# A change to a kernel

A Trainium2 kernel in raw Bass. Each change is traced through the code before it is run; then its result is given, and at the end why.

## The inputs

From the reference program:

~~~python
kernel_name = 'mk_metaformer_d1_conv_nhwc256_r2_0e5ce5'
~~~

The reference program's inputs, by name, type and shape:

~~~text
x: float32 [1, 192, 192, 128]
L0_conv_l_pair: float32 [1, 192, 192, 128]
L0_conv_protein_pair: float32 [1, 192, 192, 128]
L0_conv_inter_pair: float32 [1, 192, 192, 128]
L0_conv_z_mask: float32 [1, 192, 192]
L0_conv_ln_g: float32 [128]
L0_conv_ln_b: float32 [128]
L0_conv_lnc_g: float32 [64]
L0_conv_lnc_b: float32 [64]
L0_conv_Wg1: float32 [128, 64]
L0_conv_bg1: float32 [64]
L0_conv_Wg2: float32 [128, 64]
L0_conv_bg2: float32 [64]
L0_conv_Wg3: float32 [128, 64]
L0_conv_bg3: float32 [64]
L0_conv_W1: float32 [128, 64]
L0_conv_b1: float32 [64]
L0_conv_W2: float32 [128, 64]
L0_conv_b2: float32 [64]
L0_conv_W3: float32 [128, 64]
L0_conv_b3: float32 [64]
L0_conv_Wend: float32 [128, 128]
L0_conv_bend: float32 [128]
L0_conv_Wsum: float32 [64, 128]
L0_conv_bsum: float32 [128]
L0_ffn_Wr: float32 [128, 8]
L0_ffn_br: float32 [8]
L0_ffn_W1: float32 [8, 128, 256]
L0_ffn_b1: float32 [8, 256]
L0_ffn_W2: float32 [8, 256, 128]
L0_ffn_b2: float32 [8, 128]
L0_ffn_gamma: float32 [128]
L0_ffn_beta: float32 [128]
~~~

## The kernel

This version passes the check below. Parts that the changes do not touch are left out, as marked.

~~~python
from contextlib import ExitStack
import concourse.bass as bass
from concourse import mybir
F32 = mybir.dt.float32
F32R = mybir.dt.float32r
I32 = mybir.dt.int32
ALU = mybir.AluOpType
ACT = mybir.ActivationFunctionType
AX = mybir.AxisListType
P = 128
N = 192
CH = 128
HID = 64
BLOCK_A = 16
HALF_A = BLOCK_A // 2
NBLK = N // BLOCK_A
LOW = BLOCK_A
HIGH = HALF_A
TPB = LOW + HIGH
NB_HIGH = N - P
CC = 8
# ... lines 22 to 27 left out
EPS5 = 1e-5
EPS6 = 1e-6
RSQRT_MAGIC = 0x5F3759DF
CHUNKS = ((0, 8), (8, 16), (16, 24))
# ... lines 32 to 36 left out
class Chain:
    def __init__(self, eng, sem):
        self.eng, self.sem, self.count = eng, sem, 0
    def link(self, ins):
        self.count += 1
        ins.then_inc(self.sem, 1)
        self.eng.wait_ge(self.sem, self.count)
def load_tiles(eng, dst, src, n, sem, tiles=(0, TPB)):
    lo, hi = tiles
    for t in range(lo, min(hi, LOW), HALF_A):
        eng.dma_start(dst[:, t:t + HALF_A, :],
                      src[bass.ds(BLOCK_A * n + t, HALF_A), 0:P, :].rearrange("a b c -> b a c")).then_inc(sem, 16)
# ... lines 49 to 56 left out
LN_STEPS = 17
def ln_step(nc, dve, step, stepped, before, stats, work, channels, mulv, addv, rstd, shift, plus=0.0):
    v = nc.vector
    mean2, m2, diff, sq, var, t = (work[:, k, :] for k in range(6))
    y = rstd
    if step > 0:
        dve.wait_ge(stepped, before + step)
    if step == 0:
        ins = v.tensor_tensor(work[:, 0:2, :].rearrange("p k w -> p w k"), stats[:, :, 1:3], stats[:, :, 4:6], ALU.add)
    elif step == 1:
        ins = v.tensor_tensor(diff, stats[:, :, 1], stats[:, :, 4], ALU.subtract)
    elif step == 2:
        ins = v.scalar_tensor_tensor(sq, diff, 0.25 * mulv, diff, ALU.mult, ALU.mult)
    elif step == 3:
        ins = v.scalar_tensor_tensor(var, m2, mulv / channels, sq, ALU.mult, ALU.add)
    elif step == 4:
        ins = v.tensor_scalar(var, var, addv, None, ALU.add)
    elif step == 5:
        ins = v.tensor_scalar(t.bitcast(I32), var.bitcast(I32), 1, None, ALU.arith_shift_right)
    elif step == 6:
        ins = v.tensor_scalar(y.bitcast(I32), t.bitcast(I32), -1.0, float(RSQRT_MAGIC), ALU.mult, ALU.add)
# ... lines 78 to 85 left out
        ins = v.scalar_tensor_tensor(shift, mean2, -0.5, y, ALU.mult, ALU.mult)
    ins.then_inc(stepped, 1)
KINDS_C = 2
TRI_KIND, X2_KIND = 0, 1
def ln_pair_step(nc, dve, step, stepped, before, stats, work, channels, coefs):
    v = nc.vector
    kinds = [k for k in range(KINDS_C) if channels[k]]
    lo, hi = kinds[0], kinds[-1] + 1
    part = lambda ap: ap[:, lo:hi, :].rearrange("p k w -> p (k w)")
    mean2, m2, diff, sq, var, t = (part(work[:, q]) for q in range(6))
    y, shift = part(coefs[:, 0]), part(coefs[:, 1])
    of = stats[:, lo:hi].rearrange("p k w s -> p (k w) s")
    if step > 0:
        dve.wait_ge(stepped, before + step)
    if step == 0:
        ins = v.tensor_tensor(work[:, 0:2, lo:hi, :].rearrange("p q k w -> p (k w) q"), of[:, :, 1:3], of[:, :, 4:6], ALU.add)
    elif step == 1:
        ins = v.tensor_tensor(diff, of[:, :, 1], of[:, :, 4], ALU.subtract)
    elif step == 2:
        ins = v.scalar_tensor_tensor(sq, diff, 0.25, diff, ALU.mult, ALU.mult)
    elif step == 3:
        for k in kinds:
            ins = v.scalar_tensor_tensor(work[:, 4, k, :], work[:, 1, k, :], 1.0 / channels[k], work[:, 3, k, :], ALU.mult, ALU.add)
    elif step == 4:
        ins = v.tensor_scalar(var, var, EPS5, None, ALU.add)
    elif step == 5:
        ins = v.tensor_scalar(t.bitcast(I32), var.bitcast(I32), 1, None, ALU.arith_shift_right)
    elif step == 6:
        ins = v.tensor_scalar(y.bitcast(I32), t.bitcast(I32), -1.0, float(RSQRT_MAGIC), ALU.mult, ALU.add)
    elif step < 16:
        if step % 3 == 1:
            ins = v.tensor_tensor(t, y, y, ALU.mult)
        elif step % 3 == 2:
            ins = v.scalar_tensor_tensor(t, t, -0.5, var, ALU.mult, ALU.mult)
        else:
            ins = v.scalar_tensor_tensor(y, t, 1.5, y, ALU.add, ALU.mult)
    else:
        ins = v.scalar_tensor_tensor(shift, mean2, -0.5, y, ALU.mult, ALU.mult)
    ins.then_inc(stepped, 1)
def setup_parts(nc, d, s, ctx, ps):
    sb = lambda name, shape, dt=F32: ctx.enter_context(nc.sbuf_tensor(name, shape, dt))
    sem = lambda name: ctx.enter_context(nc.semaphore(name))
# ... lines 128 to 138 left out
    folds_made, folded, zm_turned, own = sem("folds_made"), sem("folded"), sem("zm_turned"), sem("setup_own")
# ... lines 140 to 170 left out
    def vector_first(dve):
# ... lines 172 to 174 left out
        chain = Chain(dve, own)
        v = nc.vector
        chain.link(v.tensor_tensor(ln_b[:], ln_b[:], ln_g[:], ALU.subtract))
        chain.link(v.tensor_tensor(lnc_b[:], lnc_b[:], lnc_g[:], ALU.subtract))
        v.tensor_scalar(fold[:], zeros[:], ln_b[:, 0:1], 1.0 / CH, ALU.add, ALU.mult).then_inc(folds_made, 1)
        v.tensor_scalar(foldc[:], zeros[0:HID, :], lnc_b[0:HID, 0:1], 1.0 / HID, ALU.add, ALU.mult).then_inc(folds_made, 1)
        chain.link(v.tensor_scalar(bias_row[:, 0:512], bias_row[:, 0:512], 1.0 / CH, None, ALU.mult))
        v.tensor_scalar(bias_row[:, 512:640], bias_row[:, 512:640], 1.0 / HID, None, ALU.mult).then_inc(folds_made, 1)
    def vector(dve):
        v = nc.vector
        dve.wait_ge(folded, 1)
        v.scalar_tensor_tensor(s["w_all"][:], w_raw[:], ln_g[:, 0:1], ps[:, 0, :], ALU.mult, ALU.add)
        dve.wait_ge(folded, 2)
        for h in range(2):
            half = slice(HID * h, HID * h + HID)
            v.scalar_tensor_tensor(s["ws2"][half, CH * h:CH * h + CH], ws_raw[half, :], lnc_g[half, 0:1],
                                   ps[half, 1, 0:CH], ALU.mult, ALU.add)
        dve.wait_ge(zm_turned, 3)
        zt = s["mask"][:].rearrange("p (n u) -> p n u", u=TPB)
# ... lines 194 to 213 left out
PASSES = (("x", 3, 2), ("pp", 1, 4), ("lp", 1, 4), ("ip", 1, 4))
GROUPS_A = []
for _s, (_name, _k, _size) in enumerate(PASSES):
    for _g in range(TPB // _size):
        GROUPS_A.append((_s, _g, _g * _size, _size))
NG_A = len(GROUPS_A)
PASS_START = [min(i for i, g in enumerate(GROUPS_A) if g[0] == s_) for s_ in range(len(PASSES))]
PASS_END = [max(i for i, g in enumerate(GROUPS_A) if g[0] == s_) + 1 for s_ in range(len(PASSES))]
STATS_A = [[] for _ in range(NG_A)]
COEFS_A = [[] for _ in range(NG_A)]
def share_out(table, first, per, i, ahead, items):
    for k, item in enumerate(items):
# ... lines 226 to 247 stand in the diff
    y = rstd
    if step > 0:
        dve.wait_ge(stepped, before + step)
    if step == 0:
        ins = v.tensor_tensor(work[:, 0:2, 0:tiles].rearrange("p q w -> p w q"), stats[:, :, 1:3], stats[:, :, 4:6], ALU.add)
    elif step == 1:
        ins = v.tensor_tensor(diff, stats[:, :, 1], stats[:, :, 4], ALU.subtract)
    elif step == 2:
        ins = v.scalar_tensor_tensor(sq, diff, 0.25, diff, ALU.mult, ALU.mult)
# ... lines 257 to 263 stand in the diff
        ins = v.tensor_scalar(y.bitcast(I32), t.bitcast(I32), -1.0, float(RSQRT_MAGIC), ALU.mult, ALU.add)
    elif step < 16:
        if step % 3 == 1:
            ins = v.tensor_tensor(t, y, y, ALU.mult)
        elif step % 3 == 2:
            ins = v.scalar_tensor_tensor(t, t, -0.5, var, ALU.mult, ALU.mult)
        else:
            ins = v.scalar_tensor_tensor(y, t, 1.5, y, ALU.add, ALU.mult)
    elif step == 16:
        ins = v.scalar_tensor_tensor(shift, mean2, -0.5, y, ALU.mult, ALU.mult)
    else:
        v.tensor_scalar(shift, shift, 1.0, None, ALU.add).then_inc(ready, 1)
        return
    ins.then_inc(stepped, 1)
# ... lines 278 to 281 left out
OPERAND_AT = {name: sum(OPERAND_SIZES[:k]) + OPERAND_SIZES[k] - OPERAND for k, name in enumerate(OPERANDS)}
def operand_views(flat):
    return {name: flat[:, sum(OPERAND_SIZES[:k]):sum(OPERAND_SIZES[:k + 1])] for k, name in enumerate(OPERANDS)}
def operand_loads(bufs, d, name, g, a_lo, a_hi):
    lo, hi = CC * a_lo, CC * a_hi
    view = lambda name, rows, g: d[name][rows, bass.ds(g, 1), lo:hi].rearrange("b o c -> b (o c)")
    to = lambda rows=slice(0, P), shift=0: bufs[name][rows, lo + shift:hi + shift]
# ... lines 289 to 296 left out
                        g + NCG * (name == "ab2_low")))]
N_LOADS = 9
def project_phase(nc, d, s):
    with ExitStack() as ctx:
        sb = lambda name, shape, dt=F32: ctx.enter_context(nc.sbuf_tensor(name, shape, dt))
# ... lines 302 to 316 stand in the diff
        ip_prod = sb("ip_prod", [P, 4, 4 * HID])
        low_out = [sb("low_ab", [P, 2 * NCG, LOW * CC]), sb("low_pp", [P, NCG, LOW * CC]), sb("low_lp", [P, NCG, LOW * CC])]
        high_out = [sb("high_ab", [P, 2 * NCG, HIGH * CC]), sb("high_pp", [P, NCG, HIGH * CC]), sb("high_lp", [P, NCG, HIGH * CC])]
# ... lines 320 to 327 stand in the diff
        gated, masked, multiplied = sem("gated"), sem("masked"), sem("multiplied")
        stored = [sem("stored_ab"), sem("stored_pp"), sem("stored_lp")]
        setup = setup_parts(nc, d, s, ctx, psZ[:].rearrange("p a b c -> p (a b) c"))
        setup_sync, setup_scalar, setup_gpsimd, setup_vector_first, setup_vector, setup_tensor, mask_made = setup
        block = ctx.enter_context(nc.Block())
        srcs = [d[name] for name, _, _ in PASSES]
        def ahead(G, step, last):
            if G + step < NG_A:
                return G + step, GROUPS_A[G + step]
            return None if last else (G + step, GROUPS_A[G + step - NG_A])
        def act_share(i, t0):
            return 2 if (i == 1 and t0 < 12) or (i == 3 and t0 == TPB - 4) else 1
        def act_tiles(i, t0, size):
            return list(range(t0, t0 + act_share(i, t0)))
        def pool_tiles(i, t0, size):
            return list(range(t0 + act_share(i, t0), t0 + size))
        def all_blocks(body):
            for n in range(NBLK):
                body(n, n == NBLK - 1)
        @block.sync
        def _(sp):
# ... lines 349 to 352 left out
            def load_third(i, k, n):
                load_tiles(sp, tiles_in[i], srcs[i], n, loaded[i][k], CHUNKS[k])
            for k in range(len(CHUNKS)):
                load_third(0, k, 0)
            setup_sync(sp)
            for i in range(1, len(PASSES)):
                for k in range(len(CHUNKS)):
                    load_third(i, k, 0)
            def body(n, last):
                for i in range(len(PASSES)):
                    if not last:
                        for k in range(len(CHUNKS)):
                            sp.wait_ge(turned, NG_A * n + PASS_START[i] + CHUNKS[k][1] // PASSES[i][2])
                            load_third(i, k, n + 1)
                    else:
                        sp.wait_ge(turned, NG_A * n + PASS_END[i])
                        sp.wait_ge(stored[min(i, 2)], 48 * n)
                        load_operands(OPERANDS[2 * i:2 * i + 2], 0, N - BLOCK_A)
                    if i < 3:
                        sp.wait_ge(multiplied, NG_A * n + PASS_END[i])
                        dst = (d["s_ab"], d["s_pp"], d["s_lp"])[i]
                        sp.dma_start(dst[0:P, :, bass.ds(CC * BLOCK_A * n, CC * BLOCK_A)],
                                     low_out[i][:]).then_inc(stored[i], 16)
                        for h in range(2):
                            sp.dma_start(dst[P:N, :, bass.ds(CC * BLOCK_A * n + CC * HALF_A * h, CC * HALF_A)],
                                         high_out[i][64 * h:64 * h + 64]
                                         ).then_inc(stored[i], 16)
            for n in range(NBLK):
                body(n, n == NBLK - 1)
            for i in range(3):
                sp.wait_ge(stored[i], 48 * NBLK)
            load_operands(OPERANDS, N - BLOCK_A, N)
        def norm(wait, engine_op, sem_out, n, G, which, last):
# ... lines 386 to 395 stand in the diff
            def op(x, r, b):
                return nc.scalar.activation(x, x, ACT.Identity, bias=b, scale=r)
            def copy_turned(n, count, grp):
                i, g, t0, size = grp
                act.wait_ge(turned, NG_A * n + count + 1)
                need(act, projected, NG_A * n + count - 1)
# ... lines 402 to 408 stand in the diff
                    k = PASSES[i][1]
                    act.wait_ge(projected, NG_A * n + G + 1)
                    if i == 0:
                        z = psZ[:, G % 3, :, 3 * HID:6 * HID]
                    else:
                        z = psZ[:, G % 3, 0, :].rearrange("p (t c) -> p t c", t=size)[:, :, HID:2 * HID]
# ... lines 415 to 420 stand in the diff
            copy_turned(0, 0, GROUPS_A[0])
            all_blocks(body)
        @block.gpsimd
        def _(pool):
            def op(x, r, b):
                return nc.gpsimd.tensor_scalar(x, x, r, b, ALU.mult, ALU.add)
            def wait(sem, value):
                wait_by_event(pool, sem, value, pool_passed)
            def times_ab3(n, g):
                pool.wait_ge(multiplied, NG_A * n + AT_IP + g + 1)
                tiles = slice(4 * g, 4 * g + 4)
                nc.gpsimd.tensor_tensor(s["tri"][:, TPB * n + 4 * g:TPB * n + 4 * g + 4, :],
                                        ip_prod[:, g % 4, :].rearrange("p (t c) -> p t c", t=4),
# ... lines 434 to 445 stand in the diff
                        times_ab3(n - 1, g + QG - 2)
            setup_gpsimd(pool)
            for G in (-3, -2, -1):
                norm(wait, op, normed_pool, 0, G, pool_tiles, False)
            pool.wait_ge(mask_made, 1)
            all_blocks(body)
            for g in (QG - 2, QG - 1):
                times_ab3(NBLK - 1, g)
        @block.tensor
        def _(pe):
# ... lines 456 to 459 left out
            def turn(n, count, grp):
                i, g, t0, size = grp
                pe.wait_ge(normed_act, NG_A * n + count + 1)
                pe.wait_ge(normed_pool, NG_A * n + count + 1)
                need(pe, copied, NG_A * n + count - 1)
                for j in range(size):
                    ins = nc.tensor.transpose(psT[:, count % 2, j * P:j * P + P], tiles_in[i][:, t0 + j, :], s["ident"][:])
                ins.then_inc(turned, 1)
            def body(n, last):
                for G, (i, g, t0, size) in enumerate(GROUPS_A):
                    nxt = ahead(G, 1, last)
                    if nxt:
                        turn(n, *nxt)
                    pe.wait_ge(copied, NG_A * n + G + 1)
                    need(pe, multiplied, NG_A * n + G - 2)
                    for j in range(size):
                        out = psZ[:, G % 3, j, 0:6 * HID] if i == 0 else psZ[:, G % 3, 0, j * P:j * P + P]
                        ins = nc.tensor.matmul(out, xT[:, G % 2, j * P:j * P + P], rhs[i], start=True, stop=True)
                    ins.then_inc(projected, 1)
            turn(0, 0, GROUPS_A[0])
            pe.wait_ge(mask_made, 1)
            all_blocks(body)
# ... lines 482 to 516 stand in the diff
                        dve.wait_ge(masked, (TPB // 2) * n + g + 1)
                    else:
                        dve.wait_ge(gated, NG_A * n + G + 1)
                    if g == 0 and i < 3:
                        need(dve, stored[i], 48 * n)
# ... lines 522 to 525 left out
                    if i < 3:
                        buf, a, t = (low_out[i], LOW, t0) if t0 < LOW else (high_out[i], HIGH, t0 - LOW)
                        out = buf[:].rearrange("p g (a c) -> p g a c", a=a)[:, :, t:t + size, :].rearrange("p g a c -> p a g c")
                    gate = sig[:, G % 2, :]
                    if i == 0:
# ... lines 531 to 534 left out
                        v.tensor_tensor(ab3[:, t0:t0 + size, :], z[:, :, 2 * HID:3 * HID], gate[:, :, 2 * HID:3 * HID],
# ... lines 536 to 541 left out
                                            gate.rearrange("p t (g c) -> p t g c", c=CC), ALU.mult).then_inc(multiplied, 1)
                        else:
                            prod = ip_prod[:, g % 4, :].rearrange("p (t c) -> p t c", t=size)
                            v.tensor_tensor(prod, z, gate, ALU.mult).then_inc(multiplied, 1)
            for t in range(TPB):
# ... lines 547 to 553 stand in the diff
            all_blocks(body)
def mix_buffers(s):
    shared = s["shared"]
    X, H = 2 * TPB * CH, 8 * CH
    return (shared[:, 0:X].rearrange("p (r t c) -> p r t c", r=2, t=TPB),
# ... lines 559 to 564 left out
def triangle_phase(nc, d, s):
    with ExitStack() as ctx:
        sb = lambda name, shape, dt=F32: ctx.enter_context(nc.sbuf_tensor(name, shape, dt))
        sem = lambda name: ctx.enter_context(nc.semaphore(name))
# ... lines 569 to 596 left out
        def _(sp):
# ... lines 598 to 603 left out
            for p in range(2):
                for k, ch in enumerate(CHUNKS):
                    load_tiles(sp, mix_buffers(s)[0][:, p], d["x"], p, s["loaded_x"][p][k], ch)
        @block.tensor
        def _(pe):
            ident = s["ident"]
            def turn(Q):
# ... lines 611 to 615 left out
                ends = lambda ap: ap.rearrange("p (e j) -> p e j", e=2)[:, :, P:N]
                for half, a in ((wide, 0), (high, P)):
                    for e in range(2):
                        nc.tensor.transpose(half[:, N * e:N * e + P], row(par, "ab1_low", a, 2 * q + e), ident[:])
                    ins = nc.tensor.transpose(ends(half), row(par, "ab1_high", a, 2 * q), ident[:])
                ins.then_inc(turned, 1)
            turn(0)
            for C in range(HID):
# ... lines 624 to 632 left out
                for k, (sta, mov) in enumerate(steps):
                    nc.tensor.matmul(out[:, 0:N], sta[:, 0:P], mov, start=(k == 0), stop=(k == 2))
                for k, (sta, mov) in enumerate(steps):
# ... lines 636 to 643 left out
        def _(act):
# ... lines 645 to 651 left out
        def _(pool):
# ... lines 653 to 657 left out
        def _(dve):
# ... lines 659 to 663 left out
            def add(tiles, part):
                nc.vector.tensor_tensor(tiles, part, tiles, ALU.add).then_inc(taken, 1)
            pack(0)
            for C in range(HID):
# ... lines 668 to 671 left out
                add(tri[:, :, 0:LOW, C], src[:, 0:N].rearrange("p (n u) -> p n u", u=LOW))
                add(tri[:, :, LOW:TPB, C], src[:, N:N + N // 2].rearrange("p (n u) -> p n u", u=HIGH))
PAIRS = TPB // 2
CHUNK_OF = [k for k, (lo, hi) in enumerate(CHUNKS) for _ in range(lo, hi)]
def mix_phase(nc, d, s):
    with ExitStack() as ctx:
        sb = lambda name, shape, dt=F32: ctx.enter_context(nc.sbuf_tensor(name, shape, dt))
        sem = lambda name: ctx.enter_context(nc.semaphore(name))
        x_in, xh = mix_buffers(s)
        x2 = sb("x2_c", [P, 2, TPB, CH])
        coef_x = sb("coef_x_now", [P, 2, 2, TPB])
        coefs = sb("coefs_c", [P, 2, 2, KINDS_C, TPB])
        coef_t, coef_2 = coefs[:, :, :, TRI_KIND, :], coefs[:, :, :, X2_KIND, :]
        tri_n = sb("tri_n", [P, 4, 2, HID])
        xT, gate, y = sb("xT_c", [P, 2, 3 * P]), sb("end_gate", [P, 2, 2, CH]), sb("y_c", [P, 2, 2, CH])
        stats = sb("stats_c", [P, 2, KINDS_C, TPB, 6])
        stats_t, stats_x = stats[:, :, TRI_KIND], stats[:, :, X2_KIND]
        work = sb("work_c", [P, 6, KINDS_C, TPB])
# ... lines 690 to 692 left out
        chunk_sems = lambda name: [sem(f"{name}_{k}") for k in range(len(CHUNKS))]
        loaded_x = s["loaded_x"]
        stored = [chunk_sems(f"stored_x2{par}") for par in range(2)]
        coefx_ready, normed_act, normed_pool = sem("coefx_ready"), sem("normed_act_c"), sem("normed_pool_c")
# ... lines 697 to 699 left out
        statted_t, statted_x, pool_passed = sem("statted_t"), sem("statted_x"), sem("pool_passed_c")
        stepped, shifted_t, coefst_ready, coefs2_ready = (
# ... lines 702 to 728 left out
        def _(sp):
            def slot(m, par, j):
                n = 2 * m + par
                for k, (lo, hi) in enumerate(CHUNKS):
                    if j == hi // 2 - 1:
                        sp.wait_ge(x2_made, PAIRS * n + hi // 2)
                        sp.dma_start(d["s_x2"][bass.ds(n, 1), :, lo * CH:hi * CH].rearrange("o p c -> (o p) c"),
                                     x2[:, par, lo:hi, :].rearrange("p t c -> p (t c)")).then_inc(stored[par][k], 16)
# ... lines 737 to 739 left out
            for par in range(2):
                for k in range(len(CHUNKS)):
                    sp.wait_ge(stored[par][k], 16 * NBLK // 2)
        def norm_x(wait, op, sem_out, m, par, j, which):
            n, t = 2 * m + par, 2 * j + which
            k = CHUNK_OF[t]
            if j == 0:
                wait(coefx_ready, n + 1)
            if 2 * j == CHUNKS[k][0]:
                wait(loaded_x[par][k], 16 * CHUNK_DMAS[k] * (m + 1))
            if not isinstance(m, int) or PAIRS * n + j > 3:
                wait(turned, PAIRS * n + j - 3)
            op(xh[:, j % 4, which, :], x_in[:, par, t, :], coef_x[:, par, 0, t:t + 1], coef_x[:, par, 1, t:t + 1]
               ).then_inc(sem_out, 1)
        def norm_tri(wait, op, sem_out, m, par, j, which):
            n, t = 2 * m + par, 2 * j + which
            if j == 0:
                wait(coefst_ready, n + 1)
            if not isinstance(m, int) or PAIRS * n + j > 3:
                wait(turned, PAIRS * n + j - 3)
            op(tri_n[:, j % 4, which, :], s["tri"][:, bass.ds(TPB * n + t, 1), :].rearrange("p o c -> p (o c)"),
               coef_t[:, par, 0, t:t + 1], coef_t[:, par, 1, t:t + 1]).then_inc(sem_out, 1)
        @block.scalar
        def _(act):
            def op(out, x, r, b):
                return nc.scalar.activation(out, x, ACT.Identity, bias=b, scale=r)
# ... lines 766 to 770 left out
            def slot(m, par, j):
                c = PAIRS * (2 * m + par) + j
                three, one = after(m, par, j, 3), after(m, par, j, 1)
                if three:
                    norm_x(act.wait_ge, op, normed_act, *three, 0)
# ... lines 776 to 782 left out
            for j in range(3):
                norm_x(act.wait_ge, op, normed_act, 0, 0, j, 0)
# ... lines 785 to 788 left out
        def _(pool):
            def op(out, x, r, b):
                return nc.gpsimd.tensor_scalar(out, x, r, b, ALU.mult, ALU.add)
            def wait(sem, value):
                wait_by_event(pool, sem, value, pool_passed)
            def slot(m, par, j):
                n = 2 * m + par
                three = after(m, par, j, 3)
                if three:
                    norm_x(wait, op, normed_pool, *three, 1)
                    norm_tri(wait, op, tri_normed_pool, *three, 1)
                k = CHUNK_OF[2 * j]
                pool.wait_ge(y_made, PAIRS * n + j + 1)
                if 2 * j == CHUNKS[k][0]:
# ... lines 803 to 805 left out
                nc.gpsimd.tensor_tensor(x2[:, par, 2 * j:2 * j + 2, :], y[:, j % 2], x_in[:, par, 2 * j:2 * j + 2, :],
                                        ALU.add).then_inc(x2_made, 1)
            for j in range(3):
                norm_x(wait, op, normed_pool, 0, 0, j, 1)
                norm_tri(wait, op, tri_normed_pool, 0, 0, j, 1)
            all_pairs(slot)
        @block.tensor
        def _(pe):
            w_end = s["w_all"][:, 6 * HID:6 * HID + CH]
            def turn(m, par, j):
                c = PAIRS * (2 * m + par) + j
                pe.wait_ge(normed_act, c + 1)
                pe.wait_ge(normed_pool, c + 1)
# ... lines 819 to 825 left out
            def slot(m, par, j):
# ... lines 827 to 845 left out
                if there(rm, rpar):
                    if pair == 0:
                        pe.wait_ge(coefs2_ready, 2 * rm + rpar + 1)
                    if pair % 2 == 1:
                        ends = isinstance(rm, int) and 2 * rm + rpar == NBLK - 1 and pair == PAIRS - 1
                        for k in range(4):
                            t = 2 * pair - 2 + k
                            ins = nc.tensor.matmul(s["psR"][32 * k:32 * k + 1, 0:CH], coef_2[:, rpar, 0, t:t + 1], x2[:, rpar, t, :],
                                                   start=False, stop=ends)
                        ins.then_inc(routed, 2)
            nc.tensor.matmul(s["psR"][:, 0:CH], s["ones"][0:HID, :], s["ws2"][0:HID, CH:2 * CH], start=True, stop=False)
            turn(0, 0, 0)
            all_pairs(slot, PAIRS + ROUTE_FROM)
        @block.vector
        def _(dve):
            v = nc.vector
# ... lines 862 to 868 stand in the diff
                    ins = v.bn_stats(stats_t[:, par, t, :], s["tri"][:, bass.ds(TPB * n + t, 1), :].rearrange("p o c -> p (o c)"))
                if j == PAIRS - 1:
                    ins.then_inc(statted_t, 1)
            def coef_step(m, par, step):
                n = 2 * m + par
                before = LN_STEPS * n
                tri_there, x2_there = there(m, par), there(m - 1, par)
                now = coefs[:, par]
                if step < LN_STEPS:
                    if step == 0:
                        if tri_there:
                            dve.wait_ge(statted_t, n + 1)
                        if x2_there:
                            dve.wait_ge(statted_x, n - 1)
                            need(dve, routed, PAIRS * (n - 3) + 2)
                    ln_pair_step(nc, dve, step, stepped, before, stats[:, par], work, (HID if tri_there else 0, CH if x2_there else 0), now)
                elif step == LN_STEPS:
                    dve.wait_ge(stepped, before + LN_STEPS)
                    if tri_there:
                        v.tensor_scalar(now[:, 1, TRI_KIND, :], now[:, 1, TRI_KIND, :], 1.0, None, ALU.add).then_inc(shifted_t, 1)
                    if x2_there:
                        v.tensor_copy(s["coef_2"][:, :, bass.ds(TPB * (n - 2), TPB)], coef_2[:, par]).then_inc(coefs2_ready, 1)
                elif tri_there:
                    dve.wait_ge(shifted_t, n + 1)
                    zm = s["mask"][:, bass.ds(TPB * n, TPB)].unsqueeze(1).broadcast_to([P, 2, TPB])
                    v.tensor_tensor(coef_t[:, par], coef_t[:, par], zm, ALU.mult).then_inc(coefst_ready, 1)
            def stats_x2(m, par, j):
                n = 2 * m + par
                dve.wait_ge(x2_made, PAIRS * n + j + 1)
                for t in (2 * j, 2 * j + 1):
                    ins = v.bn_stats(stats_x[:, par, t, :], x2[:, par, t, :])
                if j == PAIRS - 1:
                    ins.then_inc(statted_x, 1)
            def slot(m, par, j):
                n = 2 * m + par
                now, ahead, behind = there(m, par), there(*next_block(m, par)), there(*last_block(m, par))
                first, per = (6, 7) if isinstance(m, int) and (m, par) == (0, 0) else (1, 3)
                for part in range(max(per, 4)):
                    if (ahead or behind) and j >= first and part < per and per * (j - first) + part < chain_steps:
                        coef_step(*next_block(m, par), per * (j - first) + part)
                    if part == 1 and now:
# ... lines 910 to 917 left out
                    if part == 2:
                        if j > 0 and now:
# ... lines 920 to 928 left out
            for step in range(chain_steps):
                coef_step(0, 0, step)
            all_pairs(slot, ROUTE_FROM)
def load_x2(eng, d, s, n, k):
    lo, hi = CHUNKS[k]
    eng.dma_start(s["x2"][:, lo:hi, :].rearrange("p t c -> p (t c)"),
                  d["s_x2"][bass.ds(n, 1), :, lo * CH:hi * CH].rearrange("o p c -> (o p) c")).then_inc(s["x2_loaded"][k], 16)
def norm_x2(nc, s, n, g, i):
    t = 4 * g + i
    r, b = (s["coef_2"][:, q, bass.ds(TPB * n + t, 1)] for q in range(2))
    ins = nc.vector.tensor_scalar(s["xh_d"][:, g % 2, i, :], s["x2"][:, t, :], r, b, ALU.mult, ALU.add)
    if i == 3:
        ins.then_inc(s["normed_d"], 1)
def route_phase(nc, d, s):
    with ExitStack() as ctx:
        sb = lambda name, shape, dt=F32: ctx.enter_context(nc.sbuf_tensor(name, shape, dt))
        sem = lambda name: ctx.enter_context(nc.semaphore(name))
# ... lines 946 to 960 left out
        loaded, below_made, own, own_a = sem("route_loaded"), sem("below_made"), sem("dve_own_r"), sem("act_exp")
# ... lines 962 to 971 left out
        def _(pool):
# ... lines 973 to 977 left out
        def _(sp):
            sp.dma_start(wr[:], d["Wr"]).then_inc(loaded, 16)
            sp.dma_start(br[:], d["br"].rearrange("(o e) -> o e", o=1)).then_inc(loaded, 16)
            for k in range(len(CHUNKS)):
# ... lines 982 to 985 left out
            for k in range(2):
                e = sp.value_load(chosen[0:1, k:k + 1], min_val=0, max_val=E - 1)
                at = bass.ds(e, 1)
                half = slice(k * FF // P, (k + 1) * FF // P)
                sp.dma_start(s["w1"][:, k * FF:(k + 1) * FF], d["W1e"][at].rearrange("o c f -> (o c) f")).then_inc(experts_loaded, 16)
                sp.dma_start(w2_raw[:, half, :], d["W2e"][at].rearrange("o (c p) d -> p (o c) d", p=P)).then_inc(experts_loaded, 16)
                sp.dma_start(b1_rows[half, :], d["b1e"][at].rearrange("o (c p) -> (o c) p", p=P)).then_inc(experts_loaded, 16)
                sp.dma_start(b2_raw[0:1, k, :], d["b2e"][at]).then_inc(experts_loaded, 16)
# ... lines 994 to 996 left out
        def _(pe):
# ... lines 998 to 1013 left out
        def _(act):
# ... lines 1015 to 1021 left out
        def _(dve):
            chain = Chain(dve, own)
            v = nc.vector
            L = chain.link
            v.reduce_sum(shift_sum[:], s["coef_2"][:, 1, :], AX.X).then_inc(summed_shift, 1)
            dve.wait_ge(s["routed"], PAIRS * NBLK)
# ... lines 1028 to 1072 left out
            v.scalar_tensor_tensor(b2_row[:], b2_raw[:, 0, :], w_col[0:1, 0:1], b2_raw[:, 1, :], ALU.mult, ALU.add).then_inc(b2_made, 1)
# ... lines 1074 to 1084 left out
def ffn_phase(nc, d, s):
    with ExitStack() as ctx:
        sb = lambda name, shape, dt=F32: ctx.enter_context(nc.sbuf_tensor(name, shape, dt))
        sem = lambda name: ctx.enter_context(nc.semaphore(name))
# ... lines 1089 to 1094 left out
        stats, work, coef = sb("stats_d", [P, TPB, 6]), sb("work_d", [P, 6, TPB]), sb("coef_d", [P, 2, 2, TPB])
# ... lines 1096 to 1098 left out
        loaded, stored = s["x2_loaded"], [sem(f"stored_out_{i}") for i in range(len(CHUNKS))]
# ... lines 1100 to 1104 left out
        statted, stepped = sem("statted_d"), sem("coef_stepped_d")
# ... lines 1106 to 1120 left out
        def at(m, par, g):
# ... lines 1122 to 1129 left out
        def _(sp):
            def store(m, par, k):
                n = 2 * m + par
                lo, hi = CHUNKS[k]
                sp.wait_ge(final, NG * n + hi // 4)
                if hi <= LOW:
                    sp.dma_start(d["out"][bass.ds(BLOCK_A * n + lo, hi - lo), 0:P, :].rearrange("a b c -> b a c"),
                                 o_buf[:, lo:hi, :]).then_inc(stored[k], 16)
                else:
                    for h in range(2):
                        sp.dma_start(d["out"][bass.ds(BLOCK_A * n + HALF_A * h, HALF_A), P:N, :].rearrange("a b c -> b a c"),
                                     o_buf[64 * h:64 * h + 64, lo:hi, :]).then_inc(stored[k], 16)
            def slot(m, par, g):
                nxt = other(m, par, g, NG)
                if there(m) and nxt and g % 2 == 1:
                    sp.wait_ge(normed, at(m, par, g) + 1)
                    sp.wait_ge(x2b_made, at(m, par, g) + 1)
# ... lines 1147 to 1151 left out
            for k in range(len(CHUNKS)):
                sp.wait_ge(stored[k], 16 * CHUNK_DMAS[k] * NBLK)
# ... lines 1154 to 1159 left out
        def _(act):
            def op(out, x, r, b):
                return nc.scalar.activation(out, x, ACT.Identity, bias=b, scale=r)
            def copy_turned(m, par, g):
                act.wait_ge(turned, at(m, par, g) + 1)
                need(act, raised, NCHUNK * (at(m, par, g) - 1))
                nc.scalar.copy(xT_high[:, g % 2, :], psT[:, g % 2, :]).then_inc(copied, 1)
            def slot(m, par, g):
                if there(m):
                    G = at(m, par, g)
# ... lines 1170 to 1177 left out
                if old:
                    act.wait_ge(stepped, LN_STEPS * (2 * old[0] + old[1] + 1))
# ... lines 1180 to 1184 left out
        def _(pe):
            def turn(m, par, g):
                pe.wait_ge(normed, at(m, par, g) + 1)
# ... lines 1188 to 1191 left out
            def lower(m, par, g):
                pe.wait_ge(gelued, NCHUNK * (at(m, par, g) + 1))
# ... lines 1194 to 1199 left out
            def slot(m, par, g):
                one, nxt = other(m, par, g, -1), other(m, par, g, 1)
                if there(m):
                    G = at(m, par, g)
# ... lines 1204 to 1218 left out
        def _(pool):
            def spread(row):
                return row.unsqueeze(1).broadcast_to([P, 4, CH])
            def times_gamma(m, par, g):
                pool.wait_ge(u_made, at(m, par, g) + 1)
                first_split = NG * NBLK - SCALE_LAG
                if isinstance(m, int) and at(m, par, g) >= first_split:
                    pool.wait_ge(u_made_dve, at(m, par, g) - first_split + 1)
                nc.gpsimd.tensor_tensor(u[:, g % 2], u[:, g % 2], spread(s["gamma"][:]), ALU.mult).then_inc(scaled, 1)
            def add_rows(m, par, g):
                G, k = at(m, par, g), CHUNK_OF[4 * g]
                pool.wait_ge(normed, G + 1)
                need(pool, v_made, G - 2)
                nc.gpsimd.tensor_tensor(xb[:, g % 3], xh[:, g % 2], spread(s["b2"][:]), ALU.add).then_inc(xb_made, 1)
                if 4 * g == CHUNKS[k][0]:
                    pool.wait_ge(loaded[k], 16 * (2 * m + par + 1))
                need(pool, final, G - 2 * NG + 1)
                nc.gpsimd.tensor_tensor(x2b[:, par, 4 * g:4 * g + 4, :], x2[:, 4 * g:4 * g + 4, :], spread(s["beta"][:]),
                                        ALU.add).then_inc(x2b_made, 1)
# ... lines 1238 to 1246 left out
        def _(dve):
            v = nc.vector
            def norm(m, par, g, i):
                G = at(m, par, g)
                if i == 0:
                    k = CHUNK_OF[4 * g]
                    if 4 * g == CHUNKS[k][0]:
                        dve.wait_ge(loaded[k], 16 * (2 * m + par + 1))
                    need(dve, turned, G - 1)
                    need(dve, xb_made, G - 1)
                norm_x2(nc, s, 2 * m + par, g, i)
            def split_low(m, par, g):
                G = at(m, par, g)
# ... lines 1260 to 1263 left out
            def stats_of(m, par, g, i):
                if i == 0:
                    dve.wait_ge(v_made, at(m, par, g) + 1)
                ins = v.bn_stats(stats[:, 4 * g + i, :], vv[:, par, 4 * g + i, :])
                if i == 3:
                    ins.then_inc(statted, 1)
            def coef_step(m, par, step):
                n = 2 * m + par
                before = LN_STEPS * n
                if step == 0:
                    dve.wait_ge(statted, NG * (n + 1))
                    need(dve, stepped, before)
                    need(dve, u_made, NG * (n - 1))
                ln_step(nc, dve, step, stepped, before, stats, work, CH, 1.0, EPS5, coef[:, par, 0, :], coef[:, par, 1, :])
            def add_residual(m, par, g):
                G = at(m, par, g)
# ... lines 1280 to 1282 left out
                v.tensor_tensor(vv[:, par, 4 * g:4 * g + 4, :], psY[:, g % 2, :].rearrange("p (t c) -> p t c", t=4), xb[:, g % 3],
                                ALU.add).then_inc(v_made, 1)
            def scale(m, par, g):
                dve.wait_ge(stepped, LN_STEPS * (2 * m + par + 1))
                need(dve, final, at(m, par, g) - 1)
                scale_op(lambda out, x, r, b: v.tensor_scalar(out, x, r, b, ALU.mult, ALU.add), m, par, g, range(2, 4), u_made_dve)
            def finish(m, par, g):
                n, k = 2 * m + par, CHUNK_OF[4 * g]
                dve.wait_ge(scaled, at(m, par, g) + 1)
                if 4 * g == CHUNKS[k][0]:
                    need(dve, stored[k], 16 * CHUNK_DMAS[k] * n)
                tiles = slice(4 * g, 4 * g + 4)
                v.tensor_tensor(o_buf[:, tiles, :], u[:, g % 2], x2b[:, par, tiles, :], ALU.add).then_inc(final, 1)
            FIRST_STEPS = 7
            def slot(m, par, g):
# ... lines 1298 to 1303 left out
                if g == 2 and whole:
                    steps = list(range(FIRST_STEPS, LN_STEPS))
                def step():
                    if steps:
                        coef_step(whole[0], whole[1], steps.pop(0))
# ... lines 1309 to 1313 left out
                for i in range(4):
                    step()
                    if nxt2:
                        norm(*nxt2, i)
# ... lines 1318 to 1325 left out
                if not there(m):
                    late = other(m, par, g, -SCALE_LAG)
                    if late:
                        scale(*late)
# ... lines 1330 to 1333 left out
def metaformer_kernel(nc, x, l_pair, protein_pair, inter_pair, z_mask, ln_g, ln_b, lnc_g, lnc_b, Wg1, bg1, Wg2, bg2,
# ... lines 1335 to 1340 left out
    scratch = lambda name, shape: nc.dram_tensor(name, shape, F32, kind="Internal").ap()
    d["s_ab"] = scratch("scratch_ab", (N, 2 * NCG, N * CC))
    d["s_pp"] = scratch("scratch_pp", (N, NCG, N * CC))
    d["s_lp"] = scratch("scratch_lp", (N, NCG, N * CC))
    d["s_x2"] = scratch("scratch_x2", (NBLK, P, TPB * CH))
# ... lines 1346 to 1352 stand in the diff
        for name in ("w1_high", "w1_low"):
            s[name] = ctx.enter_context(nc.sbuf_tensor(name, [P, 2 * FF], F32R))
        s["x2_loaded"] = [ctx.enter_context(nc.semaphore(f"loaded_d_{k}")) for k in range(len(CHUNKS))]
        s["normed_d"], s["routed"] = (ctx.enter_context(nc.semaphore(k)) for k in ("normed_d", "routed"))
        chunk_sems = lambda name: [ctx.enter_context(nc.semaphore(f"{name}_{k}")) for k in range(len(CHUNKS))]
        s["loaded_x"] = [chunk_sems(f"loaded_xc{par}") for par in range(2)]
        s["operands_loaded"] = [ctx.enter_context(nc.semaphore(f"loaded_{k}")) for k in ("even", "odd")]
        s["shared"] = ctx.enter_context(nc.sbuf_tensor("shared", [P, SPARE + len(PASSES) * TPB * CH], F32))
        s["operands"] = operand_views(s["shared"])
        s["x2"], s["xh_d"] = ffn_inputs(s)
        with nc.sbuf_tensor("tri", [P, NBLK * TPB, HID], F32) as tri:
# ... lines 1364 to 1390 left out
~~~

## The check

Each version is built for the chip and then run in the instruction-level simulator with its race detector on. The run must end, and the outputs must be finite and agree with the reference within bounds. A version can fail by a data race, a semaphore race, a deadlock, NaN or inf, wrong values, a read of memory that it has not written, or a refusal by the build. The simulator fills memory that was never written with NaN and refuses most reads of bytes that still belong to an earlier tile.

## Change 1, to the kernel above

~~~diff
--- before.py
+++ after.py
@@ -226,22 +226,33 @@
         table[first + k // per].append((i, ahead, item))
 QG = TPB // 4
 AT_X, AT_PP, AT_LP, AT_IP = 0, PASS_END[0], PASS_END[1], PASS_END[2]
-TRIO, ALONE = 0, 1
-CHAIN_OF = ((ALONE, 0), (TRIO, 0), (TRIO, 1), (TRIO, 2))
+IP_SPLIT = CHUNKS[1][1]
+IP_TAIL = TPB - IP_SPLIT
+EARLY, LATE = 0, 1
+EARLY_TILES, LATE_TILES = 2 * TPB + IP_SPLIT, IP_TAIL + TPB
 CHAIN_STEPS = LN_STEPS + 1
-LP_EARLY = 16
-FIRST_TRIO = [[] for _ in range(NG_A)]
-share_out(FIRST_TRIO, AT_X, 8, 2, 0, range(TPB))
-share_out(FIRST_TRIO, AT_X + 3, 8, 3, 0, range(TPB))
-share_out(STATS_A, AT_X, 4, 2, 0, range(LP_EARLY, TPB))
-share_out(STATS_A, AT_X + 2, 6, 3, 0, range(TPB))
-share_out(COEFS_A, AT_X + 6, 6, TRIO, 0, range(CHAIN_STEPS))
-share_out(STATS_A, AT_PP, 4, 0, 1, range(TPB))
-share_out(COEFS_A, AT_LP + 1, 4, ALONE, 1, range(CHAIN_STEPS))
-share_out(STATS_A, AT_LP + 1, 4, 1, 1, range(16))
-share_out(STATS_A, AT_IP, 4, 1, 1, range(16, TPB))
-share_out(STATS_A, AT_IP + 2, 4, 2, 1, range(LP_EARLY))
-def chain_step(nc, dve, step, stepped, before, stats, work, scale, rstd, shift, ready):
+LP_AHEAD = 12
+def chain_of(i, t):
+    if i == 0:
+        return LATE, IP_TAIL + t
+    if i == 3 and t >= IP_SPLIT:
+        return LATE, t - IP_SPLIT
+    return EARLY, TPB * (i - 1) + t
+FIRST_STATS = [[] for _ in range(NG_A)]
+share_out(FIRST_STATS, AT_X, 8, 2, 0, range(TPB))
+share_out(FIRST_STATS, AT_X + 2, 8, 3, 0, range(IP_SPLIT))
+share_out(STATS_A, AT_X, 6, 2, 0, range(LP_AHEAD, TPB))
+share_out(STATS_A, AT_X + 2, 6, 3, 0, range(IP_SPLIT))
+share_out(COEFS_A, AT_X + 4, 4, EARLY, 0, range(CHAIN_STEPS))
+share_out(STATS_A, AT_X + 9, 4, 3, 0, range(IP_SPLIT, TPB))
+share_out(STATS_A, AT_X + 11, 4, 0, 1, range(IP_SPLIT))
+share_out(STATS_A, AT_PP + 4, 4, 0, 1, range(IP_SPLIT, TPB))
+share_out(COEFS_A, AT_LP, 4, LATE, 1, range(CHAIN_STEPS))
+share_out(STATS_A, AT_LP + 1, 1, 1, 1, range(4))
+share_out(STATS_A, AT_LP + 5, 4, 1, 1, range(4, 8))
+share_out(STATS_A, AT_IP, 5, 1, 1, range(8, TPB))
+share_out(STATS_A, AT_IP + 3, 4, 2, 1, range(LP_AHEAD))
+def chain_step(nc, dve, step, stepped, before, stats, work, parts, rstd, shift, ready):
     v = nc.vector
     tiles = stats.shape[1]
     mean2, m2, diff, sq, var, t = (work[:, q, 0:tiles] for q in range(6))
@@ -257,7 +268,8 @@
     elif step == 3:
         ins = v.scalar_tensor_tensor(var, m2, 1.0 / CH, sq, ALU.mult, ALU.add)
     elif step == 4:
-        ins = v.tensor_scalar(var, var, scale[0], scale[1], ALU.mult, ALU.add)
+        for lo, hi, factor, addend in parts:
+            ins = v.tensor_scalar(var[:, lo:hi], var[:, lo:hi], factor, addend, ALU.mult, ALU.add)
     elif step == 5:
         ins = v.tensor_scalar(t.bitcast(I32), var.bitcast(I32), 1, None, ALU.arith_shift_right)
     elif step == 6:
@@ -302,15 +314,15 @@
         sem = lambda name: ctx.enter_context(nc.semaphore(name))
         tiles_in = [s["shared"][:, SPARE + TPB * CH * i:SPARE + TPB * CH * (i + 1)].rearrange("p (t c) -> p t c", t=TPB)
                     for i in range(len(PASSES))]
-        chain_stats = [sb("stats_trio", [P, 3 * TPB, 6]), sb("stats_x", [P, TPB, 6])]
-        work = sb("work_a", [P, 6, 3 * TPB])
-        trio_coefs = sb("coefs_trio", [P, 2, 3 * TPB])
-        stats = [chain_stats[chain][:, TPB * k:TPB * k + TPB] for chain, k in CHAIN_OF]
+        chain_stats = [sb("stats_early", [P, EARLY_TILES, 6]), sb("stats_late", [P, LATE_TILES, 6])]
+        work = sb("work_a", [P, 6, EARLY_TILES])
+        early_coefs = sb("coefs_early", [P, 2, EARLY_TILES])
         def coef_at(n, i, q, t):
-            if i == 0:
-                return s["coef_x"][:, q, TPB * n + t:TPB * n + t + 1]
-            at = TPB * CHAIN_OF[i][1] + t
-            return trio_coefs[:, q, at:at + 1]
+            chain, k = chain_of(i, t)
+            if chain == EARLY:
+                return early_coefs[:, q, k:k + 1]
+            k += LATE_TILES * (n + (i == 3))
+            return s["coef_x"][:, q, k:k + 1]
         xT = sb("xT_a", [P, 2, 4 * P])
         sig = sb("sig_a", [P, 2, 2 * 3 * HID])
         ab3 = sb("ab3_a", [P, TPB, HID])
@@ -320,8 +332,8 @@
         psT = ctx.enter_context(nc.psum_tensor("psT_a", [P, 2, 512], F32))
         psZ = ctx.enter_context(nc.psum_tensor("psZ_a", [P, 3, 2, 512], F32))
         loaded = [[sem(f"loaded_{name}_{k}") for k in range(len(CHUNKS))] for name, _, _ in PASSES]
-        statted = [sem(f"statted_{name}") for name, _, _ in PASSES]
-        coefs_ready, own, pool_passed = [sem("trio_ready"), sem("coefx_made")], sem("coef_stepped_a"), sem("pool_passed_a")
+        statted = [sem("statted_early"), sem("statted_late")]
+        coefs_ready, own, pool_passed = [sem("early_ready"), sem("late_ready")], sem("coef_stepped_a"), sem("pool_passed_a")
         q_made = sem("q_made")
         normed_act, normed_pool = sem("normed_act"), sem("normed_pool")
         turned, copied, projected = sem("turned"), sem("copied"), sem("projected")
@@ -386,10 +398,12 @@
             if ahead(G, 3, last) is None:
                 return
             count, (i, g, t0, size) = ahead(G, 3, last)
-            if g == 0:
-                wait(coefs_ready[CHAIN_OF[i][0]], n + count // NG_A + 1)
+            n += count // NG_A
+            if g == 0 or (i == 3 and t0 == IP_SPLIT):
+                chain = chain_of(i, t0)[0]
+                wait(coefs_ready[chain], n + 1 + (chain == LATE and i == 3))
             for t in which(i, t0, size):
-                ins = engine_op(tiles_in[i][:, t, :], coef_at(n + count // NG_A, i, 0, t), coef_at(n + count // NG_A, i, 1, t))
+                ins = engine_op(tiles_in[i][:, t, :], coef_at(n, i, 0, t), coef_at(n, i, 1, t))
             ins.then_inc(sem_out, 1)
         @block.scalar
         def _(act):
@@ -402,7 +416,6 @@
                 nc.scalar.copy(xT[:, count % 2, 0:size * P], psT[:, count % 2, 0:size * P]).then_inc(copied, 1)
             def body(n, last):
                 for G, (i, g, t0, size) in enumerate(GROUPS_A):
-                    norm(act.wait_ge, op, normed_act, n, G, act_tiles, last)
                     nxt = ahead(G, 1, last)
                     if nxt:
                         copy_turned(n, *nxt)
@@ -415,6 +428,7 @@
                     need(act, multiplied, NG_A * n + G - 1)
                     nc.scalar.activation(sig[:, G % 2, 0:size * k * HID].rearrange("p (t c) -> p t c", t=size),
                                          z, ACT.Sigmoid).then_inc(gated, 1)
+                    norm(act.wait_ge, op, normed_act, n, G, act_tiles, last)
             setup_scalar(act)
             for G in (-3, -2, -1):
                 norm(act.wait_ge, op, normed_act, 0, G, act_tiles, False)
@@ -434,12 +448,12 @@
                                         ab3[:, tiles, :], ALU.mult).then_inc(q_made, 1)
             def body(n, last):
                 for G, (i, g, t0, size) in enumerate(GROUPS_A):
-                    norm(wait, op, normed_pool, n, G, pool_tiles, last)
                     if i == 0:
                         pool.wait_ge(gated, NG_A * n + G + 1)
                         gates = sig[:, G % 2, 0:size * 3 * HID].rearrange("p (t c) -> p t c", t=size)
                         zm = s["mask"][:, bass.ds(TPB * n + t0, size)].unsqueeze(2).broadcast_to([P, size, 3 * HID])
                         nc.gpsimd.tensor_tensor(gates, gates, zm, ALU.mult).then_inc(masked, 1)
+                    norm(wait, op, normed_pool, n, G, pool_tiles, last)
                     if i == 3 and g >= 2:
                         times_ab3(n, g - 2)
                     if i == 0 and g < 2 and not (isinstance(n, int) and n == 0):
@@ -482,35 +496,40 @@
         @block.vector
         def _(dve):
             v = nc.vector
-            scales = ((1.0, EPS5), (1.0 + EPS5, EPS5 * EPS6))
             chains = 0
             def stats_of(n, i, t):
                 for k in range(len(CHUNKS)):
                     if t == CHUNKS[k][0]:
                         dve.wait_ge(loaded[i][k], 16 * CHUNK_DMAS[k] * (n + 1))
-                ins = v.bn_stats(stats[i][:, t, :], tiles_in[i][:, t, :])
-                if t == TPB - 1:
-                    ins.then_inc(statted[i], 1)
+                chain, at = chain_of(i, t)
+                ins = v.bn_stats(chain_stats[chain][:, at, :], tiles_in[i][:, t, :])
+                if at == (EARLY_TILES, LATE_TILES)[chain] - 1 or (n == NBLK - 1 and (i, t) == (3, TPB - 1)):
+                    ins.then_inc(statted[chain], 1)
             def coef_step(n, chain, step):
                 nonlocal chains
                 if step == 0:
-                    for i in range(len(PASSES)):
-                        if CHAIN_OF[i][0] == chain:
-                            dve.wait_ge(statted[i], n + 1)
-                now = s["coef_x"][:, :, TPB * n:TPB * n + TPB] if chain == ALONE else trio_coefs
-                chain_step(nc, dve, step, own, LN_STEPS * chains, chain_stats[chain], work, scales[chain], now[:, 0], now[:, 1],
+                    dve.wait_ge(statted[chain], n + 1)
+                if chain == EARLY:
+                    lo, hi, now, parts = 0, EARLY_TILES, early_coefs, [(0, EARLY_TILES, 1.0, EPS5)]
+                else:
+                    lo, hi = IP_TAIL if n == 0 else 0, IP_TAIL if n == NBLK else LATE_TILES
+                    now = s["coef_x"][:, :, LATE_TILES * n + lo:LATE_TILES * n + hi]
+                    ends = ((0, IP_TAIL, 1.0, EPS5), (IP_TAIL, LATE_TILES, 1.0 + EPS5, EPS5 * EPS6))
+                    parts = [(a - lo, b - lo, factor, addend) for a, b, factor, addend in ends if lo <= a and b <= hi]
+                chain_step(nc, dve, step, own, LN_STEPS * chains, chain_stats[chain][:, lo:hi], work, parts, now[:, 0], now[:, 1],
                            coefs_ready[chain])
                 chains += step == CHAIN_STEPS - 1
             def body(n, last):
                 for G, (i, g, t0, size) in enumerate(GROUPS_A):
                     coefs, tiles = COEFS_A[G], STATS_A[G]
                     if n == 0:
-                        tiles = FIRST_TRIO[G] + [entry for entry in tiles if entry[0:2] not in ((2, 0), (3, 0))]
+                        tiles = FIRST_STATS[G] + [entry for entry in tiles if entry[0] != 2 or entry[1]]
+                        tiles = [entry for k, entry in enumerate(tiles) if entry not in tiles[:k] and not (
+                            entry[0] == 3 and entry[2] < IP_SPLIT and entry not in FIRST_STATS[G])]
                     for k in range(max(len(coefs), len(tiles))):
                         if k < len(coefs):
                             chain, ahead_by, step = coefs[k]
-                            if not (last and ahead_by):
-                                coef_step(n + ahead_by, chain, step)
+                            coef_step(n + ahead_by, chain, step)
                         if k < len(tiles) and not (last and tiles[k][1]):
                             stats_of(n + tiles[k][1], tiles[k][0], tiles[k][2])
                     if i == 0:
@@ -547,7 +566,7 @@
                 stats_of(0, 0, t)
             setup_vector_first(dve)
             for step in range(CHAIN_STEPS):
-                coef_step(0, ALONE, step)
+                coef_step(0, LATE, step)
             setup_vector(dve)
             for t in range(TPB):
                 stats_of(0, 1, t)
@@ -862,7 +881,7 @@
             chain_steps = LN_STEPS + 2
             def coef_x_of(m, par):
                 n = 2 * m + par
-                v.tensor_copy(coef_x[:, par], s["coef_x"][:, :, bass.ds(TPB * n, TPB)]).then_inc(coefx_ready, 1)
+                v.tensor_copy(coef_x[:, par], s["coef_x"][:, :, LATE_TILES * n + IP_TAIL:LATE_TILES * n + LATE_TILES]).then_inc(coefx_ready, 1)
             def stats_tri(m, par, j):
                 n = 2 * m + par
                 for t in (2 * j, 2 * j + 1):
@@ -1346,7 +1365,7 @@
     with ExitStack() as ctx:
         s = {}
         for name, shape in (("ident", [P, P]), ("ones", [P, P]), ("w_all", [P, 6 * HID + CH]), ("ws2", [P, 2 * CH]),
-                            ("mask", [P, NBLK * TPB]), ("coef_x", [P, 2, NBLK * TPB]), ("coef_2", [P, 2, NBLK * TPB]),
+                            ("mask", [P, NBLK * TPB]), ("coef_x", [P, 2, (NBLK + 1) * LATE_TILES]), ("coef_2", [P, 2, NBLK * TPB]),
                             ("w1", [P, 2 * FF]), ("w2", [P, NCHUNK, CH]), ("b1", [P, NCHUNK]), ("b2", [P, CH]),
                             ("gamma", [P, CH]), ("beta", [P, CH])):
             s[name] = ctx.enter_context(nc.sbuf_tensor(name, shape, F32))
~~~

### Trace

1. The hunks, in order.
 - Tables: `TRIO/ALONE` become `EARLY/LATE`; new `chain_of`, `FIRST_STATS`, and new positions in `STATS_A` and `COEFS_A`. `chain_step` takes `parts`.
 - Step 4: one `tensor_scalar` per part on slices of `var`.
 - Buffers: `stats_early` [P,64,6], `stats_late` [P,32,6], `work_a` [P,6,64], `coefs_early` [P,2,64]; `coef_at` indexes `early_coefs` or `s["coef_x"]`.
 - Semaphores: `statted` goes from four to two; `coefs_ready` is renamed.
 - `norm`: new wait on `coefs_ready`, also at `t0 == IP_SPLIT`.
 - Scalar and Pool: `norm` moves to later in each body trip.
 - Vector: new `stats_of`, `coef_step`, the `n == 0` filter, and no guard on `last` for coefs; the setup chain becomes LATE.
 - Mix phase: `coef_x_of` reads a plain slice. Kernel: `coef_x` is [P,2,13*32].

2. Constants. TPB = 24, so PASSES give 12 + 6 + 6 + 6 groups and NG_A = 30, with AT_X = 0, AT_PP = 12, AT_LP = 18, AT_IP = 24. IP_SPLIT = 16, IP_TAIL = 8, EARLY_TILES = 64, LATE_TILES = 32, CHAIN_STEPS = 18.

3. Do the indices of `chain_of` tile the buffers? pp gives 0..23, lp 24..47, ip 0..15 gives 48..63, all EARLY. LATE has ip 16..23 at 0..7 and x at 8..31. In `coef_x`, x of block n sits at 32n+8+t and the ip tail of block n at 32(n+1)+t-16. Block 11's tail ends at 32*12+7 = 391, inside 416. The LATE chain at n = 0 uses lo = 8, hi = 32; at n = 12 it uses lo = 0, hi = 8. The `parts` filter gives one part for each of those and two for the middle. Writer and reader agree.

4. The tables, using `table[first + k // per].append((i, ahead, item))`.
 - `share_out(STATS_A, AT_X, 6, 2, 0, range(LP_AHEAD, TPB))`: lp 12..23 in groups 0 and 1.
 - `share_out(STATS_A, AT_X + 2, 6, 3, 0, range(IP_SPLIT))`: ip 0..5 in group 2, 6..11 in group 3, 12..15 in group 4.
 - `share_out(COEFS_A, AT_X + 4, 4, EARLY, 0, range(CHAIN_STEPS))`: steps 0..3 in group 4, and so on, with 16 and 17 in group 8.
 - ip 16..23 in groups 9 and 10; next x 0..15 in 11..14, 16..23 in 16 and 17; LATE steps in 18..22; next pp from 19 to 27; next lp 0..11 in 27..29.

5. Block 0. `FIRST_STATS` puts lp in groups 0..2 and ip 0..15 in groups 2 and 3. The filter drops the `STATS_A` lp entries with ahead 0. At group 2 the regular ip 0..5 repeat FIRST entries and go; at group 3, 6 and 7 are not in `FIRST_STATS[3]` and go, and 8..11 are repeats; at group 4, 12..15 are not in `FIRST_STATS[4]` and go. So ip 15 is measured once, in group 3, at index 63, and `statted[EARLY]` becomes 1. Group 4 then waits for n+1 = 1, which is met. Block 0 passes this point.

6. Block 1, group 4: is ip 15 measured before step 0 asks for it? The issuing loop is
 `for k in range(max(len(coefs), len(tiles))): if k < len(coefs): ... coef_step(...)`, then `if k < len(tiles) ...: stats_of(...)`.
 In group 4 `coefs` is EARLY steps 0..3 and `tiles` is ip 12, 13, 14, 15. At k = 0 the first thing issued is `coef_step(1, EARLY, 0)`, with `dve.wait_ge(statted[chain], n + 1)`, that is `statted_early >= 2`.

7. Who can raise it to 2? The only increment is in `stats_of`: `if at == (EARLY_TILES, LATE_TILES)[chain] - 1 or (n == NBLK - 1 and (i, t) == (3, TPB - 1))`. For EARLY that is index 63, meaning ip t = 15. The second clause is ip 23, which is LATE. Block 1's ip 15 is `tiles[3]` of the same group 4, issued at k = 3. Could it have been issued earlier, as a look-ahead from block 0? The entries with ahead 1 cover passes 0, 1 and 2 only; none covers ip. So the count is 1 when the wait is reached.

8. Could the Vector engine pass the wait and run the later `bn_stats`? Both come from one body traced on `@block.vector`, so the wait precedes the `bn_stats` instructions in one instruction stream. The Trainium skill describes Vector's queue as strict FIFO, with a program counter per engine; no second stream on it could issue ip 15. The `bn_stats` that would increment the semaphore stands behind the wait it must satisfy. Vector stops for ever in block 1, group 4; PE then stops on `multiplied`, Scalar on `projected`, Pool on `gated`.

9. Does LATE have the same fault? x 23 of block n+1 lies in group 17 and step 0 in group 18, so the increment precedes the wait. The setup measures x before `coef_step(0, LATE, 0)`. At the last block the x entries are skipped, but ip 23 in group 10 increments through the second clause: the count is 13 and the wait for n = 12 asks 13. LATE closes.

10. The moved `norm` calls. At G = 0 Scalar and Pool now normalise group 3 after the gate; the prologue supplied groups 0..2 (`for G in (-3, -2, -1)`), so the PE turn of group 1 has its input. Group 12 is normalised at G = 9, after EARLY ends in group 8; group 28 (t0 = 16) at G = 25, after LATE ends in group 22, with the wait at n+2. No cycle arises here, in particular none before block 1.

11. Data order up to the stop. `work_a` serves both chains, but each chain step waits on `own` counted by `LN_STEPS * chains`, and the last step reads and writes only the shift, not `work`. `early_coefs` is first written in block 0, before any reader passes `coefs_ready`. Next-block pp statistics overwrite `stats_early` from group 19, after EARLY's reads in groups 4..8 have been waited on through `own`. No unordered pair shows before the stop.

12. Build side. The slices of `var` are fp32 SBUF operands of `tensor_scalar`, legal on Vector. `coef_x_of` drops `bass.ds` for a plain slice; whether `m` can be a register there rests on `all_pairs`, whose lines are left out, so this is a small open risk of a refusal. The added SBUF is modest: `coef_x` grows from 2*288 to 2*416 floats, 1 KiB per partition, while `work_a` and the coefs shrink.

13. Weighing. The certain fault is the self-wait of step 8: on any schedule Vector in block 1 waits for a second `statted_early` increment that it issues only after that wait. Block 0 hides it because its own table finishes ip 15 one group earlier. The forecast is a deadlock.

Verdict before the run: it deadlocks (chance of passing: 3 in 100).

### Result

The version deadlocked.

~~~text
DeadlockException: Deadlock detected!
simulate(): machine quiescent with 30 timeline(s) still parked — deadlock:
  core 0 I-122: parked on SemWait { wait: SyncWait { sync_type: semaphore, id: 134, ant_name: Some("turned"), wait_mode: sem_ge_imm, wait_value: Some(42), wait_reg: None }, receive_overhead_ns: 0 }
  core 0 I-3343: parked on SemWait { wait: SyncWait { sync_type: semaphore, id: 137, ant_name: Some("gated"), wait_mode: sem_ge_imm, wait_value: Some(37), wait_reg: None }, receive_overhead_ns: 35 }
  core 0 I-4936: parked on SemWait { wait: SyncWait { sync_type: semaphore, id: 139, ant_name: Some("multiplied"), wait_mode: sem_ge_imm, wait_value: Some(35), wait_reg: None }, receive_overhead_ns: 29 }
[cut]
~~~

## Trying a fix

Step 8 found this fault. "multiplied" 35 is 30 + G - 1 at G = 6 in Scalar, or 30 + G - 2 at G = 7 in PE; either way block 1's group 4 never multiplied. With EARLY starting in group 4, the regular statistics of ip 0 to 15 must end before group 4. The message is cut.

~~~diff
--- before.py
+++ after.py
@@ -243,5 +243,5 @@
 share_out(FIRST_STATS, AT_X + 2, 8, 3, 0, range(IP_SPLIT))
 share_out(STATS_A, AT_X, 6, 2, 0, range(LP_AHEAD, TPB))
-share_out(STATS_A, AT_X + 2, 6, 3, 0, range(IP_SPLIT))
+share_out(STATS_A, AT_X + 2, 8, 3, 0, range(IP_SPLIT))
 share_out(COEFS_A, AT_X + 4, 4, EARLY, 0, range(CHAIN_STEPS))
 share_out(STATS_A, AT_X + 9, 4, 3, 0, range(IP_SPLIT, TPB))
~~~

Eight per group puts ip 0..7 in group 2 and 8..15 in group 3, so index 63 increments statted_early before group 4 asks for it, in every block. Block 0 now sees exact repeats, which its filter drops. The waits for loaded chunks stay in groups 2 and 3, and the EARLY chain keeps its place. The remaining risk is a fault in later blocks or in the mix phase, such as the plain slice of coef_x, which the deadlock hid. Chance of passing: 88 in 100.

The patched version passed the check.

The run confirms that measuring ip 0 to 15 in groups 2 and 3 cures the fault in simulation; the patched version was not run on a chip. It adds no wait and gives up no part of the change: ip 6, 7 and 12 to 15 each move one group earlier. LATE needs no such mending. The forecast's doubt about the plain slice could no longer concern a refusal by the build, since the failing version had already been built; only a fault in the run was still open.

## Why change 1 failed

The rule comes from the code: one engine's instruction stream cannot pass a wait whose only remaining increment it issues later.

Before the change, `LP_EARLY` and `share_out(STATS_A, AT_X + 2, 6, 3, 0, range(TPB))` finished the statistics in group 5, and the TRIO chain began at `AT_X + 6`. The change began EARLY in the group that still held the last tile.

The code would hang a chip too, since Vector waits on itself; not run.

The trace in hindsight. The verdict of a deadlock was right. Steps 6 to 8 decided it.

Step 8 is false in "Scalar on `projected`". In block 1 at G = 6 Scalar needs `projected` 37, and PE can supply that once `multiplied` is 34. Scalar then stops on `multiplied`. The body of `need` is left out, so this reading of it is likely rather than shown.

Step 12's doubt about a refusal was settled when the failing version was built and reached the simulator; the patched version keeps that slice and passes. Steps 9 to 11 found no second fault, and the patched version's result agrees. Step 11 is too wide in "each chain step waits on `own`": `if step > 0` leaves out step 0. The reuse of `work_a` is still ordered, because step 17 of the chain before has already waited for step 16 on the same engine.

To carry over. When work is rescheduled into shared slots of one engine, check in a steady trip, not only in the specially filled first one, that an increment which a wait still needs, and which only that engine gives, is issued before the wait. Where both fall in one slot, follow the loop's issue order inside it.
